# A change to a kernel

A Trainium2 kernel in Tile for eight cores. Each change is traced through the code before it is run; then its result is given, and at the end why.

## The inputs

From the reference program:

~~~python
kernel_name = 'mk_xattn_ffn_d1_seqx_r4_b64dce'
~~~

The reference program's inputs, by name, type and shape, before any split over the cores:

~~~text
x: bfloat16 [8, 512, 256]
ctx_1024: bfloat16 [8, 512, 256]
L0_xattn_Wq: bfloat16 [256, 256]
L0_xattn_bq: bfloat16 [256]
L0_xattn_Wk: bfloat16 [256, 256]
L0_xattn_bk: bfloat16 [256]
L0_xattn_Wv: bfloat16 [256, 256]
L0_xattn_bv: bfloat16 [256]
L0_xattn_Wo: bfloat16 [256, 256]
L0_xattn_bo: bfloat16 [256]
L0_ffn_W1: bfloat16 [8, 1024, 256]
L0_ffn_b1: bfloat16 [8, 1024]
L0_ffn_W2: bfloat16 [8, 256, 1024]
L0_ffn_b2: bfloat16 [8, 256]
~~~

## The kernel

This version passes the check below.

~~~python
from concourse import bass, mybir
from concourse.replica_groups import get_cc_xor_peer_info
BF = mybir.dt.bfloat16
F32 = mybir.dt.float32
I32 = mybir.dt.int32
ACTF = mybir.ActivationFunctionType
ALU = mybir.AluOpType
AX = mybir.AxisListType
ET = mybir.EngineType
NH, HD, S, D, DI = 16, 16, 512, 256, 1024
KT = 4
NC = 4
LN_EPS = 1e-5
HP = HD + 1
SAFE_SQ = (4.0 * 60.0) ** 2
IF_SLOT = 10
def input_shard_spec():
    cores = ("core_a", "core_b", "hbm")
    return {
        "x": (cores, None, None),
        "ctx_1024": (cores, None, None),
        "L0_ffn_W1": (cores, None, None),
        "L0_ffn_b1": (cores, None),
        "L0_ffn_W2": (cores, None, None),
        "L0_ffn_b2": (cores, None),
    }
def _unit_groups():
    return [list(range(u, min(u + 3, NC * NH))) for u in range(0, NC * NH, 3)]
def kernel(tc, ins, outs):
    nc = tc.nc
    out = outs[0]
    x_d, ctx_d = ins["x"], ins["ctx_1024"]
    wq_d, wk_d, wv_d, wo_d = (ins["L0_xattn_W" + k] for k in "qkvo")
    bq_d, bk_d, bv_d, bo_d = (ins["L0_xattn_b" + k] for k in "qkvo")
    w1_d, b1_d, w2_d, b2_d = (ins["L0_ffn_" + k] for k in ("W1", "b1", "W2", "b2"))
    PE, ACT, DVE, POOL, SP = ET.PE, ET.Activation, ET.DVE, ET.Pool, ET.SP
    with (
        tc.sbuf_pool(name="sb", bufs=1) as sb,
        tc.sbuf_pool(name="wk", bufs=2) as wk,
        tc.psum_pool(name="ps", bufs=1) as ps,
    ):
        recv = [sb.tile([128, 7, D], BF, name=f"recv{c}") for c in range(NC)]
        osb = [sb.tile([128, D], BF, name=f"osb{c}") for c in range(NC)]
        P = [ps.tile([128, 512], F32, name=f"p{k}", offset=2048 * k) for k in range(6)]
        pv = ps.tile([128, 512], F32, name="pv", offset=2048 * 6)
        m0 = ps.tile([128, 512], F32, name="m0", offset=2048 * 7)
        scB = ps.tile([128, 3, 512], F32, name="scB", offset=0)
        scA = ps.tile([128, 3, 512], F32, name="scA", offset=2048 * 3)
        sc = [scB, scA]
        def bf(t):
            return t.bitcast(BF)
        ctxn = sb.tile([128, KT, D], BF, name="ctxn")
        xn_nat = sb.tile([128, NC, D], BF, name="xn_nat")
        wqn = sb.tile([128, 2, D], BF, name="wqn")
        wkn = sb.tile([128, 2, D], BF, name="wkn")
        wvn = sb.tile([128, 2, D], BF, name="wvn")
        won = sb.tile([128, 2, D], BF, name="won")
        w1n = sb.tile([128, 8, D], BF, name="w1n")
        w2n = sb.tile([128, 2, DI], BF, name="w2n")
        brow = sb.tile([12, 128], BF, name="brow")
        b1r = sb.tile([128, DI], BF, name="b1r")
        bvr = sb.tile([128, D], BF, name="bvr")
        ident = sb.tile([128, 128], BF, name="ident")
        zer = sb.tile([128, 512], BF, name="zer")
        wkT = sb.tile([128, 2, NH, 32], BF, name="wkT")
        wqT = sb.tile([128, 2, NH, 32], BF, name="wqT")
        v_aug = sb.tile([128, KT, NH, HP], BF, name="v_aug")
        nhalf = sb.tile([128, NC], F32, name="nhalf")
        blk = sb.tile([128, 4], BF, name="blk")
        xv = x_d[0].rearrange("(p t) d -> p t d", t=NC)
        w3 = lambda w: w[:, :].rearrange("(o p) d -> p o d", p=128)
        browp = brow[:].rearrange("r (j e) -> r j e", e=32)
        nc.sync.dma_start(out=xn_nat[:, 0, :], in_=xv[:, 0, :])
        nc.scalar.dma_start(out=wkn[:], in_=w3(wk_d))
        nc.sync.dma_start(out=ctxn[:], in_=ctx_d[0].rearrange("(p t) d -> p t d", t=KT))
        nc.vector.memset(zer[:], 0.0)
        nc.vector.memset(brow[:], 0.0)
        nc.gpsimd.memset(ident[:], 0.0)
        nc.gpsimd.affine_select(
            out=ident[:], in_=ident[:], compare_op=ALU.not_equal, fill=1.0, base=0,
            pattern=[[-1, 128]], channel_multiplier=1,
        )
        nc.vector.memset(browp[0:4, :, HD : HD + 1], 1.0)
        nc.sync.dma_start(out=wqn[:], in_=w3(wq_d))
        nc.scalar.dma_start(out=browp[0:4, :, 0:HD], in_=bk_d[:].rearrange("(g j d) -> g j d", j=4, d=HD))
        nc.sync.dma_start(out=browp[4:8, :, 0:HD], in_=bq_d[:].rearrange("(g j d) -> g j d", j=4, d=HD))
        nc.vector.memset(wkT[:, 0, :, :], 0.0)
        nc.vector.memset(wkT[:, 1, :, :], 0.0)
        nc.vector.memset(wqT[:, 0, :, :], 0.0)
        nc.vector.memset(wqT[:, 1, :, :], 0.0)
        nc.gpsimd.memset(nhalf[:], -0.5)
        nc.sync.dma_start(out=wvn[:], in_=w3(wv_d))
        nc.sync.dma_start(out=xn_nat[:, 1:NC, :], in_=xv[:, 1:NC, :])
        nc.sync.dma_start(out=brow[8:10, :], in_=bo_d[:].rearrange("(k p) -> k p", p=128))
        nc.sync.dma_start(out=brow[10:12, :], in_=b2_d[0].rearrange("(k p) -> k p", p=128))
        nc.sync.dma_start(out=w2n[:], in_=w2_d[0].rearrange("(o p) d -> p o d", p=128))
        nc.sync.dma_start(out=won[:], in_=w3(wo_d))
        nc.sync.dma_start(out=w1n[:], in_=w1_d[0].rearrange("(k p) d -> p k d", p=128))
        nc.sync.dma_start(out=b1r[:], in_=b1_d[0:1, :].to_broadcast([128, DI]))
        nc.sync.dma_start(out=bvr[:], in_=bv_d[:].rearrange("(a d) -> a d", a=1).to_broadcast([128, D]))
        ctxT = sb.tile([128, 2, S], BF, name="ctxT")
        qT = sb.tile([128, NC, 4, 128], BF, name="qT")
        kT = sb.tile([128, 4, S], BF, name="kT")
        bcol = sb.tile([128, 12], F32, name="bcol")
        mv1 = sb.tile([128, NC, 2], F32, name="mv1")
        ve1 = sb.tile([128, NC], F32, name="ve1")
        rs1 = sb.tile([128, NC], F32, name="rs1")
        xln = sb.tile([128, NC, D], BF, name="xln")
        xT = sb.tile([128, NC, 2, 128], BF, name="xT")
        xbT = sb.tile([128, NC, 2, 128], BF, name="xbT")
        wvT = sb.tile([128, 2, D], BF, name="wvT")
        w2T = sb.tile([128, 8, D], BF, name="w2T")
        weff = sb.tile([128, 2, D], BF, name="weff")
        cen = sb.tile([128, 256], BF, name="cen")
        wg = sb.tile([128, 2, 512], BF, name="wg")
        ri = sb.tile([128, 2, 512], BF, name="ri")
        bop = sb.tile([128, 2], F32, name="bop")
        beffb = sb.tile([128, 4, 128], BF, name="beffb")
        beff = sb.tile([128, D], F32, name="beff")
        ksq = sb.tile([128, 4, S], BF, name="ksq")
        qsq = sb.tile([128, 4, S], BF, name="qsq")
        sq = sb.tile([128, 2, 128], BF, name="sq")
        pb1 = sb.tile([128, 2, DI], F32, name="pb1")
        pbv = sb.tile([128, 2, D], F32, name="pbv")
        bcs = sb.tile([128, 4], F32, name="bcs")
        bob = sb.tile([128, D], F32, name="bob")
        xb = sb.tile([128, NC - 1, D], F32, name="xb")
        def tr(dst, src):
            p = src.shape[0]
            nc.tensor.transpose(dst, src, ident[0:p, 0:p])
        def ln1_stats(c):
            st = wk.tile([128, 6], F32, name="st1")
            nc.vector.bn_stats(st[:], xn_nat[:, c, :])
            nc.vector.bn_aggr(mv1[:, c, :], st[:])
        def ln1_rstd(c0, c1):
            nc.vector.tensor_scalar(ve1[:, c0:c1], mv1[:, c0:c1, 1], LN_EPS, None, op0=ALU.add)
            nc.gpsimd.tensor_tensor(rs1[:, c0:c1], ve1[:, c0:c1], nhalf[:, c0:c1], op=ALU.pow)
        def ln1_apply(c, eng):
            eng.tensor_scalar(
                xln[:, c, :], xn_nat[:, c, :], mv1[:, c, 0:1], rs1[:, c : c + 1],
                op0=ALU.subtract, op1=ALU.mult,
            )
        def k_project(g, bank, act=False):
            for kb in range(2):
                nc.tensor.matmul(
                    bank, wkT[:, kb, 4 * g : 4 * g + 4, :].rearrange("p h d -> p (h d)"),
                    ctxT[:, kb, :], start=kb == 0, stop=kb == 1,
                )
            if act:
                nc.scalar.activation(kT[:, g, :], bank, ACTF.Identity, bias=bcol[:, g : g + 1])
            else:
                nc.vector.tensor_scalar(kT[:, g, :], bank, bcol[:, g : g + 1], None, op0=ALU.add)
        def q_mms(c, g, bank):
            for kb in range(2):
                nc.tensor.matmul(
                    bank[:, g * 128 : (g + 1) * 128],
                    wqT[:, kb, 4 * g : 4 * g + 4, :].rearrange("p h d -> p (h d)"),
                    xT[:, c, kb, :], start=kb == 0, stop=kb == 1,
                )
        def q_evac(c, g0, g1, bank):
            nc.vector.tensor_tensor(
                qT[:, c, g0:g1, :], bank[:, g0 * 128 : g1 * 128].rearrange("p (g t) -> p g t", t=128),
                bcol[:, 4 + g0 : 4 + g1].unsqueeze(2).to_broadcast([128, g1 - g0, 128]), op=ALU.add,
            )
        def q_project(c, bank):
            for g in range(4):
                q_mms(c, g, bank)
            q_evac(c, 0, 4, bank)
        groups = _unit_groups()
        NG = len(groups)
        exu = sb.tile([128, 45, 512], BF, name="exu")
        ex = [exu[:, gr[0] % 45 : gr[0] % 45 + len(gr), :] for gr in groups]
        def scores(i):
            for kt in range(KT):
                for s, u in enumerate(groups[i]):
                    c, h = divmod(u, NH)
                    g, j = divmod(h, 4)
                    r = slice(32 * j, 32 * j + HP)
                    nc.tensor.matmul(
                        sc[i % 2][:, s, kt * 128 : (kt + 1) * 128],
                        kT[r, g, kt * 128 : (kt + 1) * 128], qT[r, c, g, :],
                        start=True, stop=True,
                    )
        def expo(i):
            n = len(groups[i])
            nc.scalar.activation(ex[i], sc[i % 2][:, 0:n, :], ACTF.Exp, scale=0.25)
        group_of = {u: (i, s) for i, gr in enumerate(groups) for s, u in enumerate(gr)}
        cn = [sb.tile([128, NH, HD], BF, name=f"cn{c}") for c in range(NC)]
        pvb = [pv] * NC
        def pv_unit(u):
            c, h = divmod(u, NH)
            i, s = group_of[u]
            for kt in range(KT):
                nc.tensor.matmul(
                    pvb[c][:, h * HP : (h + 1) * HP],
                    ex[i][:, s, kt * 128 : (kt + 1) * 128], v_aug[:, kt, h, :],
                    start=kt == 0, stop=kt == KT - 1,
                )
        def norm(c, h0, h1):
            rc = wk.tile([128, NH], F32, name="rc")
            pvv = pvb[c][:, 0 : NH * HP].rearrange("p (h d) -> p h d", d=HP)
            nc.vector.reciprocal(rc[:, h0:h1], pvv[:, h0:h1, HD])
            nc.vector.tensor_tensor(
                cn[c][:, h0:h1, :], pvv[:, h0:h1, 0:HD],
                rc[:, h0:h1].unsqueeze(2).to_broadcast([128, h1 - h0, HD]), op=ALU.mult,
            )
        def warm(n, bank):
            for _ in range(n):
                nc.tensor.matmul(bank, zer[:, 0:128], zer[:], start=True, stop=True)
        man = tc.manual_schedule(engines={PE, ACT, DVE, POOL})
        man.__enter__()
        warm(6, P[3][:])
        ln1_stats(0)
        ln1_rstd(0, 1)
        ct = [bf(P[0][:])[:, 0:512], bf(P[1][:])[:, 0:512]]
        for kb in range(2):
            for t in range(KT):
                tr(ct[kb][:, t * 128 : (t + 1) * 128], ctxn[:, t, kb * 128 : (kb + 1) * 128])
            nc.scalar.copy(ctxT[:, kb, :], ct[kb])
        def w_tr(dst, wn, o):
            for kb in range(2):
                tr(dst[:, kb * 128 : (kb + 1) * 128], wn[:, o, kb * 128 : (kb + 1) * 128])
        def w_evac(dst, o, src):
            nc.vector.tensor_copy(
                dst[:, :, 8 * o : 8 * o + 8, 0:HD], src.rearrange("p (k h d) -> p k h d", k=2, d=HD)
            )
        ln1_apply(0, nc.vector)
        wk_ps, wq_ps = bf(P[2][:]), bf(pv[:])
        w_tr(wk_ps[:, 0:256], wkn, 0)
        w_evac(wkT, 0, wk_ps[:, 0:256])
        xt_ps = bf(m0[:])
        for kb in range(2):
            tr(xt_ps[:, kb * 128 : (kb + 1) * 128], xln[:, 0, kb * 128 : (kb + 1) * 128])
        nc.vector.tensor_copy(xT[:, 0, :, :], xt_ps[:, 0:256].rearrange("p (k t) -> p k t", k=2))
        w_tr(wq_ps[:, 0:256], wqn, 0)
        w_evac(wqT, 0, wq_ps[:, 0:256])
        b_ps = bf(P[2][:])[:, 0:8]
        tr(b_ps, brow[0:8, :])
        nc.scalar.copy(bcol[:, 0:8], b_ps)
        for half, bank in ((0, P[4]), (1, P[5])):
            for kb in range(2):
                nc.tensor.matmul(
                    bank[:, 0:256], wkT[:, kb, 0:4, :].rearrange("p h d -> p (h d)"),
                    ctxT[:, kb, half * 256 : (half + 1) * 256], start=kb == 0, stop=kb == 1,
                )
        q_mms(0, 0, m0[:])
        nc.scalar.activation(kT[:, 0, 0:256], P[4][:, 0:256], ACTF.Identity, bias=bcol[:, 0:1])
        q_evac(0, 0, 1, m0[:])
        nc.scalar.activation(kT[:, 0, 256:512], P[5][:, 0:256], ACTF.Identity, bias=bcol[:, 0:1])
        k_project(1, P[3][:], act=True)
        q_mms(0, 1, pv[:])
        q_evac(0, 1, 2, pv[:])
        p1 = bf(P[4][:])
        w_tr(p1[:, 0:256], wkn, 1)
        w_tr(p1[:, 256:512], wqn, 1)
        w_evac(wkT, 1, p1[:, 0:256])
        w_evac(wqT, 1, p1[:, 256:512])
        outv = out[:, :, :].rearrange("b (p t) d -> t p b d", t=NC)
        def gather(cc, c):
            for arm in tc.SwitchCoreId([ET.Pool, ET.SP]):
                rank = arm.logical % 8
                if rank == 0:
                    total = 0
                    for r in range(1, 8):
                        base = (arm.logical % 128) + r
                        total += get_cc_xor_peer_info(base, r, node_id_4=arm.node_id_4).peer_dma_mask.bit_count()
                    nc.sync.dma_start(out=outv[c, :, 0, :], in_=osb[c][:])
                    if c == 0:
                        cc.wait_entry_barrier(synchronizes=[r[:] for r in recv])
                    cc.wait_inc(cc.sems[c], total, acquire=[recv[c][:]])
                    nc.sync.dma_start(out=outv[c, :, 1:8, :], in_=recv[c][:])
                else:
                    peer = get_cc_xor_peer_info(arm.logical % 128, rank, node_id_4=arm.node_id_4)
                    cc.remote_dma(
                        recv[c][:, rank - 1, :], osb[c][:], remote_sem=cc.sems[c],
                        pid=peer.peer_pid, routing_id=peer.peer_routing_id,
                        dma_engine_mask=peer.peer_dma_mask,
                    )
        def j_fill(n):
            return lambda b: warm(n, b[:])
        def j_wv(b):
            p = bf(b[:])
            for kb in range(2):
                for o in range(2):
                    tr(p[:, kb * 256 + o * 128 : kb * 256 + (o + 1) * 128], wvn[:, o, kb * 128 : (kb + 1) * 128])
            nc.vector.tensor_copy(wvT[:], p[:, 0:512].rearrange("p (k d) -> p k d", k=2))
        def j_v(half):
            def f(b):
                for t2 in range(2):
                    t = half * 2 + t2
                    for kb in range(2):
                        nc.tensor.matmul(
                            b[:, t2 * 256 : (t2 + 1) * 256], ctxT[:, kb, t * 128 : (t + 1) * 128], wvT[:, kb, :],
                            start=kb == 0, stop=kb == 1,
                        )
                nc.vector.tensor_copy(
                    v_aug[:, half * 2 : half * 2 + 2, :, 0:HD],
                    b[:].rearrange("p (t h d) -> p t h d", t=2, d=HD),
                )
            return f
        def j_k(g):
            return lambda b: k_project(g, b[:])
        def j_q0(b):
            q_mms(0, 2, b[:])
            q_mms(0, 3, b[:])
            q_evac(0, 2, 4, b[:])
        def j_stats(c):
            return lambda b: ln1_stats(c)
        def j_rstd(c0, c1):
            return lambda b: ln1_rstd(c0, c1)
        def j_xt(c0, c1):
            def f(b):
                p = bf(b[:])
                for c in range(c0, c1):
                    ln1_apply(c, nc.vector)
                for c in range(c0, c1):
                    for kb in range(2):
                        k = (c - c0) * 2 + kb
                        tr(p[:, k * 128 : (k + 1) * 128], xln[:, c, kb * 128 : (kb + 1) * 128])
                nc.vector.tensor_copy(
                    xT[:, c0:c1, :, :],
                    p[:, 0 : (c1 - c0) * 256].rearrange("p (c k t) -> p c k t", c=c1 - c0, k=2),
                )
            return f
        def j_q(c):
            return lambda b: q_project(c, b[:])
        def j_w2(kh):
            def f(b):
                p = bf(b[:])
                for k in range(4):
                    for o in range(2):
                        kk = kh * 4 + k
                        tr(p[:, k * 256 + o * 128 : k * 256 + (o + 1) * 128], w2n[:, o, kk * 128 : (kk + 1) * 128])
                for k2 in range(2):
                    nc.vector.tensor_copy(
                        w2T[:, kh * 4 + 2 * k2 : kh * 4 + 2 * k2 + 2, :],
                        p[:, k2 * 512 : (k2 + 1) * 512].rearrange("p (k d) -> p k d", k=2),
                    )
            return f
        def j_weff(ib):
            def f(b):
                for k in range(8):
                    nc.tensor.matmul(
                        b[:, ib * 256 : (ib + 1) * 256], w1n[:, k, ib * 128 : (ib + 1) * 128],
                        w2T[:, k, :], start=k == 0, stop=k == 7,
                    )
                if ib == 1:
                    nc.vector.tensor_copy(weff[:], b[:].rearrange("p (k d) -> p k d", k=2))
            return f
        def j_wc(b):
            for ib in range(2):
                for kb in range(2):
                    nc.tensor.matmul(
                        b[:, ib * 256 : (ib + 1) * 256], cen[:, (kb != ib) * 128 : (kb != ib) * 128 + 128],
                        weff[:, kb, :], start=kb == 0, stop=kb == 1,
                    )
            nc.vector.tensor_copy(ri[:, :, 256:512], b[:].rearrange("p (k d) -> p k d", k=2))
        def j_wo(b):
            p = bf(b[:])
            for kb in range(2):
                for o in range(2):
                    tr(p[:, kb * 256 + o * 128 : kb * 256 + (o + 1) * 128], won[:, o, kb * 128 : (kb + 1) * 128])
            nc.vector.tensor_copy(wg[:, :, 0:256], p[:, 0:512].rearrange("p (k d) -> p k d", k=2))
        def j_g(b):
            for ib in range(2):
                for mk in range(2):
                    nc.tensor.matmul(
                        b[:, ib * 256 : (ib + 1) * 256], won[:, mk, ib * 128 : (ib + 1) * 128],
                        ri[:, mk, 256:512], start=mk == 0, stop=mk == 1,
                    )
            nc.vector.tensor_copy(wg[:, :, 256:512], b[:].rearrange("p (k d) -> p k d", k=2))
        def j_bias(b):
            for o in range(2):
                nc.gpsimd.tensor_tensor(pb1[:, o, :], w2n[:, o, :], b1r[:], op=ALU.mult)
                nc.gpsimd.tensor_tensor(pbv[:, o, :], won[:, o, :], bvr[:], op=ALU.mult)
        def j_bias2(b):
            nc.vector.tensor_reduce(bcs[:, 2:4], pb1[:], axis=AX.X, op=ALU.add)
            nc.vector.tensor_reduce(bcs[:, 0:2], pbv[:], axis=AX.X, op=ALU.add)
            nc.vector.tensor_tensor(bcs[:], bcs[:], bcol[:, 8:12], op=ALU.add)
            nc.vector.tensor_copy(bop[:], bcs[:, 0:2])
            nc.vector.tensor_copy(beffb[:], bcs[:].unsqueeze(2).to_broadcast([128, 4, 128]))
        def j_beff(b):
            for o in range(4):
                nc.tensor.matmul(b[:, o * 128 : (o + 1) * 128], beffb[:, o, :], ident[:], start=True, stop=True)
            nc.vector.tensor_copy(bob[:], b[:, 0:256])
            nc.vector.tensor_copy(beff[:], b[:, 256:512])
            nc.gpsimd.tensor_tensor(
                xb[:], xn_nat[:, 0 : NC - 1, :], bob[:].unsqueeze(1).to_broadcast([128, NC - 1, D]), op=ALU.add
            )
        def j_xbt(b):
            p = bf(b[:])
            for kb in range(2):
                for c in range(NC):
                    tr(p[:, (kb * NC + c) * 128 : (kb * NC + c + 1) * 128], xn_nat[:, c, kb * 128 : (kb + 1) * 128])
            for kb in range(2):
                nc.vector.tensor_scalar(
                    xbT[:, :, kb, :], p[:, kb * 512 : (kb + 1) * 512].rearrange("p (c t) -> p c t", c=NC),
                    bop[:, kb : kb + 1], None, op0=ALU.add,
                )
        flag = sb.tile([1, 1], I32, name="flag")
        nm = sb.tile([128, 2], BF, name="nm")
        def j_ksq(b):
            nc.gpsimd.tensor_tensor(ksq[:], kT[:], kT[:], op=ALU.mult)
        def j_qsq(c0, c1, eng):
            def f(b):
                q = qT[:, c0:c1].rearrange("p c g t -> p c (g t)")
                eng.tensor_tensor(qsq[:, c0:c1, :], q, q, op=ALU.mult)
            return f
        def j_mx(v, k):
            def f(b):
                mx = lambda o, a_, b_: nc.vector.tensor_tensor(o, a_, b_, op=ALU.max)
                mx(v[:, 0:2, :], v[:, 0:2, :], v[:, 2:4, :])
                mx(v[:, 0, :], v[:, 0, :], v[:, 1, :])
                mx(v[:, 0, 0:256], v[:, 0, 0:256], v[:, 0, 256:512])
                mx(sq[:, k, :], v[:, 0, 0:128], v[:, 0, 128:256])
            return f
        def j_bc(b):
            tr(bf(b[:])[:, 0:12], brow[:])
            nc.vector.tensor_copy(bcol[:, 8:12], bf(b[:])[:, 8:12])
        def j_n1(b):
            for a_ in range(2):
                nc.tensor.matmul(b[:, 4 * a_ : 4 * a_ + 4], sq[:, a_, :], blk[:], start=True, stop=True)
            nc.vector.tensor_reduce(
                nm[:], b[:, 0:8].rearrange("p (a n) -> p a n", a=2), axis=AX.X, op=ALU.max
            )
        def j_n2(b):
            p = bf(b[:])
            for a in range(2):
                tr(p[0:1, a * 128 : (a + 1) * 128], nm[:, a : a + 1])
            n2 = wk.tile([1, 2], F32, name="n2")
            nc.vector.tensor_reduce(
                n2[:], p[0:1, 0:256].rearrange("p (a n) -> p a n", a=2), axis=AX.X, op=ALU.max
            )
            nc.vector.tensor_scalar(
                flag[:], n2[:, 0:1], n2[:, 1:2], SAFE_SQ, op0=ALU.mult, op1=ALU.is_gt
            )
        def t_tr(c, kb, b):
            tr(b[:, kb * 128 : (kb + 1) * 128],
               cn[c][:, 8 * kb : 8 * kb + 8, :].rearrange("p h d -> p (h d)"))
        cT = [sb.tile([128, 2, 128], BF, name=f"cT{c}") for c in range(NC)]
        def j_t1(c):
            def f(b):
                for kb in range(2):
                    t_tr(c, kb, bf(b[:]))
                nc.vector.tensor_copy(cT[c][:], bf(b[:])[:, 0:256].rearrange("p (k t) -> p k t", k=2))
            return f
        def t_stats(c, x2):
            st = wk.tile([128, 6], F32, name="st2")
            mv = wk.tile([128, 2], F32, name="mv2")
            rs = wk.tile([128, 1], F32, name="rs2")
            ve = wk.tile([128, 1], F32, name="ve2")
            nc.vector.bn_stats(st[:], x2)
            nc.vector.bn_aggr(mv[:], st[:])
            nc.vector.tensor_scalar(ve[:], mv[:, 1:2], LN_EPS, None, op0=ALU.add)
            nc.gpsimd.tensor_tensor(rs[:], ve[:], nhalf[:, 0:1], op=ALU.pow)
            return rs
        def t_out(c, b, x2):
            rs = t_stats(c, x2)
            x2b = wk.tile([128, D], F32, name="x2b")
            nc.vector.tensor_tensor(x2b[:], x2, beff[:], op=ALU.add)
            nc.vector.scalar_tensor_tensor(
                osb[c][:], b[:, 256:512], rs[:, 0:1], x2b[:], op0=ALU.mult, op1=ALU.add
            )
        def j_t2(c, cc):
            def f(b):
                for kb in range(2):
                    nc.tensor.matmul(b[:], cT[c][:, kb, :], wg[:, kb, :], start=kb == 0, stop=False)
                for kb in range(2):
                    nc.tensor.matmul(
                        b[:, 256:512], xbT[:, c, kb, :], ri[:, kb, 256:512], start=False, stop=kb == 1
                    )
                x2 = wk.tile([128, D], F32, name="x2")
                nc.vector.tensor_tensor(x2[:], b[:, 0:256], xb[:, c, :], op=ALU.add)
                t_out(c, b, x2[:])
                gather(cc, c)
            return f
        def row_max_shift():
            nmx = wk.tile([128, NH], F32, name="nmx")
            neg = sb.tile([128, NH, 32], BF, name="neg")
            nc.vector.memset(neg[:], 0.0)
            qs = sb.tile([128, 4, 128], BF, name="qs")
            with tc.For_i(0, NC, 1) as c:
                qc = qT[:, bass.ds(c, 1), :, :].rearrange("p c g t -> p (c g) t")
                nc.vector.tensor_copy(qs[:], qc)
                for h in range(NH):
                    g, j = divmod(h, 4)
                    r = slice(32 * j, 32 * j + HD)
                    bank = scA[:, h % 3, :]
                    nc.tensor.matmul(bank, qs[r, g, :], kT[r, g, :], start=True, stop=True)
                    nc.vector.tensor_reduce(nmx[:, h : h + 1], bank, axis=AX.X, op=ALU.max)
                nc.vector.tensor_scalar(neg[:, :, HD], nmx[:], -1.0, None, op0=ALU.mult)
                p = bf(scB[:, 0, :])
                for g in range(4):
                    tr(p[:, g * 128 : (g + 1) * 128], neg[:, 4 * g : 4 * g + 4, :].rearrange("p h d -> p (h d)"))
                nc.vector.tensor_tensor(qc, qs[:], p[:, 0:512].rearrange("p (g t) -> p g t", g=4), op=ALU.add)
        def redo(i):
            exv = exu[:, 0 : 2 * NH, :].rearrange("p (c g j) (b k q) -> p c g j b k q", c=2, g=4, b=2, k=2)
            ks = sb.tile([128, S], BF, name="ks")
            qs2 = sb.tile([128, 2, 128], BF, name="qs2")
            with tc.For_i(0, 4, 1) as g:
                nc.vector.tensor_copy(ks[:], kT[:, bass.ds(g, 1), :].rearrange("p a s -> p (a s)"))
                nc.vector.tensor_copy(qs2[:], qT[:, 0:2, bass.ds(g, 1), :].rearrange("p c a t -> p c (a t)"))
                for j in range(4):
                    r = slice(32 * j, 32 * j + HP)
                    pair = sc[j % 2][:, 0:2, :].rearrange("p b (k c q) -> p b k c q", k=2, c=2)
                    for kt in range(KT):
                        nc.tensor.matmul(
                            pair[:, kt // 2, kt % 2, :, :], ks[r, kt * 128 : (kt + 1) * 128],
                            qs2[r, :, :], start=True, stop=True,
                        )
                    for c in range(2):
                        nc.scalar.activation(
                            exv[:, c, bass.ds(g, 1), j, :, :, :].rearrange("p a b k q -> p (a b) k q"),
                            pair[:, :, :, c, :], ACTF.Exp, scale=0.25,
                        )
            for k in range(i + 1):
                if groups[k][-1] >= 2 * NH:
                    scores(k)
                    expo(k)
            scores(i + 1)
        with tc.collective(
            replica_groups=[list(range(8))], shared_outs=[r[:] for r in recv], sems=NC
        ) as cc:
            nc.vector.memset(v_aug[:, :, :, HD], 1.0)
            nc.gpsimd.memset(blk[:], 0.0)
            for j in range(4):
                nc.gpsimd.memset(blk[32 * j : 32 * j + HD, j : j + 1], 1.0)
            nc.gpsimd.memset(ri[:, :, 0:256], 0.0)
            for kb in range(2):
                nc.gpsimd.tensor_copy(ri[:, kb, kb * 128 : (kb + 1) * 128], ident[:])
            nc.gpsimd.memset(cen[:], -1.0 / D)
            nc.gpsimd.tensor_tensor(cen[:, 0:128], cen[:, 0:128], ident[:], op=ALU.add)
            jobs = {
                0: [(j_k(2), m0), (j_q0, pv), (j_stats(1), m0), (j_rstd(1, 2), m0)],
                1: [(j_xt(1, 2), m0), (j_k(3), pv), (j_fill(1), m0)],
                2: [(j_q(1), m0), (j_stats(2), m0), (j_stats(3), m0), (j_rstd(2, 4), m0), (j_wv, pv), (j_fill(1), m0)],
                3: [(j_xt(2, 4), m0), (j_v(0), pv), (j_ksq, m0), (j_qsq(0, 2, nc.gpsimd), m0)],
                4: [(j_q(2), m0), (j_v(1), pv)],
                5: [(j_q(3), m0), (j_qsq(2, 4, nc.vector), m0), (j_fill(2), pv)],
                6: [(j_w2(0), m0), (j_mx(ksq, 0), m0), (j_fill(1), pv)],
                7: [(j_w2(1), m0), (j_mx(qsq, 1), m0), (j_n1, pv), (j_bias, pv), (j_fill(1), pv)],
                8: [(j_weff(0), m0), (j_n2, pv), (j_bc, pv)],
                9: [(j_weff(1), m0)],
                10: [(j_wc, m0)],
                11: [(j_wo, m0), (j_bias2, pv)],
                12: [(j_g, m0)],
                13: [(j_beff, m0)],
                14: [(j_xbt, m0)],
                15: [(j_t1(0), m0)],
                16: [(j_t2(0, cc), m0)],
                17: [(j_t1(1), m0)],
                18: [(j_t2(1, cc), m0)],
                19: [(j_t1(2), m0)],
                20: [(j_t2(2, cc), m0)],
            }
            fills = {10: 1, 11: 1}
            done = {"u": 0}
            def pv_step(limit, most):
                n = 0
                while done["u"] < limit and n < most:
                    u = done["u"]
                    pv_unit(u)
                    n += 1
                    done["u"] += 1
                    if u % NH == NH - 1 and u < NC * NH - 1:
                        norm(u // NH, 0, NH)
                        break
            def upto(i):
                return groups[i][0] if i < NG else NC * NH
            scores(0)
            for i in range(NG - 1):
                expo(i)
                scores(i + 1)
                if i == IF_SLOT - 1:
                    v = nc.values_load(flag[0:1, 0:1], engines=[PE, ACT, DVE, POOL, SP], min_val=0, max_val=1)
                if i == IF_SLOT:
                    with tc.If(v > 0):
                        row_max_shift()
                        redo(i)
                for job, b in jobs.get(i, ()):
                    job(b)
                if i >= IF_SLOT:
                    pv_step(upto(i), 6)
                    for _ in range(fills.get(i, 2)):
                        nc.tensor.matmul(
                            pvb[done["u"] // NH][:, 272:512], zer[:, 0:128], zer[:, 0:240], start=True, stop=True
                        )
            L = NC - 1
            expo(NG - 1)
            lasth = upto(NG - 1) % NH
            pv_step(upto(NG - 1), 100)
            norm(L, 0, 8)
            t0 = bf(scB[:, 0, :]) if NG % 2 == 0 else bf(scA[:, 0, :])
            t_tr(L, 0, t0)
            nc.vector.tensor_copy(cT[L][:, 0, :], t0[:, 0:128])
            for kb in range(2):
                nc.tensor.matmul(m0[:], xbT[:, L, kb, :], ri[:, kb, :], start=kb == 0, stop=False)
            nc.tensor.matmul(m0[:], cT[L][:, 0, :], wg[:, 0, :], start=False, stop=False)
            norm(L, 8, lasth)
            pv_step(NC * NH, 100)
            norm(L, lasth, NH)
            t_tr(L, 1, t0)
            nc.vector.tensor_copy(cT[L][:, 1, :], t0[:, 128:256])
            nc.tensor.matmul(m0[:], cT[L][:, 1, :], wg[:, 1, :], start=False, stop=True)
            t_out(L, m0, m0[:, 0:256])
            gather(cc, L)
        man.__exit__(None, None, None)
~~~

## The check

Each version is built for the chip and then run in the instruction-level simulator with its race detector on. The run must end, and the outputs must be finite and agree with the reference within bounds. A version can fail by a data race, a semaphore race, a deadlock, NaN or inf, wrong values, a read of memory that it has not written, or a refusal by the build. The simulator fills memory that was never written with NaN and refuses most reads of bytes that still belong to an earlier tile. Tile gives a tile its slot at its first write; tiles of one tag take their slots in the order in which the code first writes them, while other ready work may be reordered; a deadlock over slots is found when the kernel is built.

## Change 1, to the kernel above

~~~diff
--- before.py
+++ after.py
@@ -121,7 +121,7 @@
         qsq = sb.tile([128, 4, S], BF, name="qsq")
         sq = sb.tile([128, 2, 128], BF, name="sq")
         pb1 = sb.tile([128, 2, DI], F32, name="pb1")
-        pbv = sb.tile([128, 2, D], F32, name="pbv")
+        pbs = sb.tile([128, 4, D], F32, name="pbs")
         bcs = sb.tile([128, 4], F32, name="bcs")
         bob = sb.tile([128, D], F32, name="bob")
         xb = sb.tile([128, NC - 1, D], F32, name="xb")
@@ -370,12 +370,15 @@
                     )
             nc.vector.tensor_copy(wg[:, :, 256:512], b[:].rearrange("p (k d) -> p k d", k=2))
         def j_bias(b):
+            add = lambda o, a_, b_: nc.gpsimd.tensor_tensor(o, a_, b_, op=ALU.add)
             for o in range(2):
                 nc.gpsimd.tensor_tensor(pb1[:, o, :], w2n[:, o, :], b1r[:], op=ALU.mult)
-                nc.gpsimd.tensor_tensor(pbv[:, o, :], won[:, o, :], bvr[:], op=ALU.mult)
+                nc.gpsimd.tensor_tensor(pbs[:, o, :], won[:, o, :], bvr[:], op=ALU.mult)
+            add(pb1[:, :, 0:512], pb1[:, :, 0:512], pb1[:, :, 512:1024])
+            add(pbs[:, 2:4, :], pb1[:, :, 0:256], pb1[:, :, 256:512])
+            add(pbs[:, :, 0:128], pbs[:, :, 0:128], pbs[:, :, 128:256])
         def j_bias2(b):
-            nc.vector.tensor_reduce(bcs[:, 2:4], pb1[:], axis=AX.X, op=ALU.add)
-            nc.vector.tensor_reduce(bcs[:, 0:2], pbv[:], axis=AX.X, op=ALU.add)
+            nc.vector.tensor_reduce(bcs[:], pbs[:, :, 0:128], axis=AX.X, op=ALU.add)
             nc.vector.tensor_tensor(bcs[:], bcs[:], bcol[:, 8:12], op=ALU.add)
             nc.vector.tensor_copy(bop[:], bcs[:, 0:2])
             nc.vector.tensor_copy(beffb[:], bcs[:].unsqueeze(2).to_broadcast([128, 4, 128]))
@@ -531,17 +534,18 @@
             nc.gpsimd.memset(cen[:], -1.0 / D)
             nc.gpsimd.tensor_tensor(cen[:, 0:128], cen[:, 0:128], ident[:], op=ALU.add)
             jobs = {
-                0: [(j_k(2), m0), (j_q0, pv), (j_stats(1), m0), (j_rstd(1, 2), m0)],
-                1: [(j_xt(1, 2), m0), (j_k(3), pv), (j_fill(1), m0)],
-                2: [(j_q(1), m0), (j_stats(2), m0), (j_stats(3), m0), (j_rstd(2, 4), m0), (j_wv, pv), (j_fill(1), m0)],
-                3: [(j_xt(2, 4), m0), (j_v(0), pv), (j_ksq, m0), (j_qsq(0, 2, nc.gpsimd), m0)],
-                4: [(j_q(2), m0), (j_v(1), pv)],
-                5: [(j_q(3), m0), (j_qsq(2, 4, nc.vector), m0), (j_fill(2), pv)],
-                6: [(j_w2(0), m0), (j_mx(ksq, 0), m0), (j_fill(1), pv)],
-                7: [(j_w2(1), m0), (j_mx(qsq, 1), m0), (j_n1, pv), (j_bias, pv), (j_fill(1), pv)],
-                8: [(j_weff(0), m0), (j_n2, pv), (j_bc, pv)],
-                9: [(j_weff(1), m0)],
-                10: [(j_wc, m0)],
+                -1: [(j_stats(1), m0), (j_stats(2), m0), (j_rstd(1, 3), m0)],
+                0: [(j_k(2), m0), (j_q0, pv), (j_fill(3), m0)],
+                1: [(j_xt(1, 2), m0), (j_k(3), pv), (j_stats(3), m0), (j_rstd(3, 4), m0), (j_fill(2), m0)],
+                2: [(j_q(1), m0), (j_xt(2, 4), pv), (j_fill(1), m0)],
+                3: [(j_q(2), m0), (j_wv, pv), (j_ksq, m0), (j_qsq(0, 2, nc.gpsimd), m0)],
+                4: [(j_q(3), m0), (j_v(0), pv)],
+                5: [(j_v(1), pv), (j_w2(0), m0), (j_qsq(2, 4, nc.vector), m0)],
+                6: [(j_w2(1), m0), (j_mx(ksq, 0), m0), (j_fill(1), pv)],
+                7: [(j_weff(0), m0), (j_mx(qsq, 1), m0), (j_bias, pv)],
+                8: [(j_n1, pv), (j_weff(1), m0)],
+                9: [(j_n2, pv), (j_wc, m0), (j_bc, pv)],
+                10: [(j_fill(1), m0)],
                 11: [(j_wo, m0), (j_bias2, pv)],
                 12: [(j_g, m0)],
                 13: [(j_beff, m0)],
@@ -553,7 +557,7 @@
                 19: [(j_t1(2), m0)],
                 20: [(j_t2(2, cc), m0)],
             }
-            fills = {10: 1, 11: 1}
+            fills = {16: 0, 18: 0, 20: 0}
             done = {"u": 0}
             def pv_step(limit, most):
                 n = 0
@@ -568,6 +572,8 @@
             def upto(i):
                 return groups[i][0] if i < NG else NC * NH
             scores(0)
+            for job, b in jobs[-1]:
+                job(b)
             for i in range(NG - 1):
                 expo(i)
                 scores(i + 1)
@@ -581,7 +587,7 @@
                     job(b)
                 if i >= IF_SLOT:
                     pv_step(upto(i), 6)
-                    for _ in range(fills.get(i, 2)):
+                    for _ in range(fills.get(i, 3)):
                         nc.tensor.matmul(
                             pvb[done["u"] // NH][:, 272:512], zer[:, 0:128], zer[:, 0:240], start=True, stop=True
                         )
~~~

### Trace

1. The diff, hunk by hunk.
   - SBUF tile `pbv` [128, 2, 256] F32 becomes `pbs` [128, 4, 256] F32, 2048 bytes more per partition.
   - `j_bias` writes `pbs[:, o, :]` and gains three `nc.gpsimd` adds over `pb1` and `pbs`. `j_bias2` makes one reduce of `pbs[:, :, 0:128]` into `bcs[:]`.
   - `jobs` gains key -1 and moves work among slots 0 to 10, on banks `m0` and `pv`.
   - `fills` becomes `{16: 0, 18: 0, 20: 0}`.
   - `jobs[-1]` is run after `scores(0)`.
   - The default filler count rises from 2 to 3, on `pv` columns 272:512.

2. Does any line still use the name `pbv`? Its uses were the declaration, the multiply in `j_bias` and the reduce in `j_bias2`; all three are replaced. The space grows by 2048 bytes. The big tiles (`exu` 46080, `recv` 14336, `pb1` 8192, and some thirty of 4096 or less) come to roughly 160 KiB, far from the 208 KiB usable.

3. Is the folded sum right? After the multiplies, `pb1[:, o, 0:1024]` holds the b1 products and `pbs[:, 0:2, 0:256]` the bv products. The first add makes 512 columns in `pb1[:, :, 0:512]`; its output coincides exactly with in0, and in1 is columns 512:1024, disjoint. The second writes `pbs[:, 2:4, 0:256]` from columns 0:256 and 256:512, shapes [128, 2, 256]. The third folds all four rows to 128 columns. The reduce gives [128, 4]: entries 0:2 from wo and bv, entries 2:4 from w2 and b1, as before. All four rows are written before the third add. The operands are F32 in SBUF, so GpSimd may take them. The Trainium skill's GPSIMD page warns that cores are not held back between Pool instructions when partitions cross cores; here each partition reads only itself, and the dependencies are on tracked tiles.

4. Layer norm order. `jobs[-1]` computes stats 1 and 2, then `ln1_rstd(1, 3)`, which reads `mv1[:, 1:3, 1]`; both are written. Slot 1 runs `j_xt(1, 2)`, then stats 3 and rstd(3, 4). Slot 2 runs `j_xt(2, 4)`, needing `rs1` 2 and 3, written in slots -1 and 1. `st1` has two slots and each tile is consumed by its own `bn_aggr`. Nothing is read early.

5. Projections against scores. Group k holds units 3k to 3k+2, and `scores(i + 1)` is traced ahead of the jobs of trip i.
   - Unit 8 (g=2) is in group 2, traced at i=1; `j_k(2)` and `j_q0` ran in slot 0.
   - Unit 12 is in group 4, traced at i=3; `j_k(3)` ran in slot 1.
   - Unit 16 (c=1) is in group 5, i=4; `j_q(1)` ran in slot 2.
   - Unit 32 is in group 10, i=9; `j_q(2)` ran in slot 3. Unit 48 is in group 16, i=15; `j_q(3)` ran in slot 4.
   All have their writers earlier.

6. Weights and banks. `j_wv` in slot 3 precedes `j_v(0)` in 4 and `j_v(1)` in 5. `j_w2` in 5 and 6 precedes `j_weff(0)` in 7. The latter fills `m0` columns 0:256; before `j_weff(1)` in slot 8 fills 256:512, does anything overwrite `m0`? `j_mx` uses no PSUM, `j_bias` none, `j_n1` uses `pv`. The second group's start=True clears written-bits over the bank but not data, and the first group is already closed, so the copy in `j_weff(1)` reads both halves whole. `j_wc` follows in 9, `j_wo` in 11, `j_g` in 12. `j_bc` writes `bcol[:, 8:12]` in 9, before `j_bias2` in 11.

7. The norm chain. `j_ksq` in 3 reads `kT` complete since slot 1. `j_qsq(0, 2)` in 3 follows `j_q(1)`; `j_qsq(2, 4)` in 5 follows `j_q(3)`. `j_mx(ksq, 0)` in 6, `j_mx(qsq, 1)` in 7 and `j_n1` in 8 (writes `nm`) are in order, and `j_n2` in 9 reads `nm`. `j_n2` ends by writing `flag[:]`, and that is its only writer.

8. Who reads `flag`? The loop body is, in order: `expo(i)`, `scores(i + 1)`, then
   `if i == IF_SLOT - 1:` `v = nc.values_load(flag[0:1, 0:1], ...)`,
   then the `If`, then `for job, b in jobs.get(i, ()): job(b)`. With `IF_SLOT = 10` the load is issued at i=9. Does `j_n2` come before it? In the old table it stood in slot 8, so it was traced at the end of trip 8, one trip earlier. In the new table it stands in slot 9, whose jobs are traced after the load in the same trip.

9. Could another line cover the early read? `flag = sb.tile([1, 1], I32, name="flag")` only declares it; no memset or DMA names it, and `jobs[-1]` does not touch it. `IF_SLOT` is not altered, nor is the load's place. Could scheduling put the write first? PE, ACT, DVE and POOL are under `manual_schedule`, and a read traced before a write gives a write-after-read dependency, which pushes `j_n2`'s write after the load. So five engines load four bytes that nothing has written, on every schedule. The tile has no first write at that point either.

10. The remaining places. Fillers: three matmuls of 240 columns on `pv` 272:512, while head results use 0:272; each `pv_unit` closes its group before a filler starts, so the cleared bits lose no open sum. At i=20 `done["u"]` is 60, index 3, in range. Slot 10's `j_fill(1)` on `m0` follows `j_wc`'s copy out, and `j_wo` overwrites it in 11. `pv` in 9 is free of head results, since `pv_step` starts at 10.

11. Weighing: the arithmetic, the banks and the other moved jobs hold. The one fault is certain: `values_load` at i=9 reads `flag` before `j_n2` has written it. It should show first as a read of unwritten memory, whether the builder notices a tile without a write or the simulator does; the printed lines favour the unwritten-read class over a generic refusal.

Verdict before the run: it reads memory that it has not written, or goes out of bounds (chance of passing: 3 in 100).

### Result

The version read memory that it had not written, or went out of bounds.

~~~text
concourse.bass_interp.WorkerFailure: Worker process crashed during simulation: 1 (exit code 1), 2 (exit code 1), 3 (exit code 1), 4 (exit code 1), 5 (exit code 1), 6 (exit code 1), 7 (exit code 1), 8 (exit code 1)
Worker 1 raised RuntimeError: Attempt to read data for sbuf tensor flag_254 (id: 65) accessed memory that's uninitialized
(The other workers' errors are in this exception's `raised`, and on stderr.)
~~~

## Why change 1 failed

Another version passed the same check. Against the failing version:

~~~diff
--- before.py
+++ after.py
@@ -13,7 +13,7 @@
 LN_EPS = 1e-5
 HP = HD + 1
 SAFE_SQ = (4.0 * 60.0) ** 2
-IF_SLOT = 10
+IF_SLOT = 11
 def input_shard_spec():
     cores = ("core_a", "core_b", "hbm")
     return {
@@ -545,19 +545,18 @@
                 7: [(j_weff(0), m0), (j_mx(qsq, 1), m0), (j_bias, pv)],
                 8: [(j_n1, pv), (j_weff(1), m0)],
                 9: [(j_n2, pv), (j_wc, m0), (j_bc, pv)],
-                10: [(j_fill(1), m0)],
-                11: [(j_wo, m0), (j_bias2, pv)],
-                12: [(j_g, m0)],
-                13: [(j_beff, m0)],
-                14: [(j_xbt, m0)],
-                15: [(j_t1(0), m0)],
-                16: [(j_t2(0, cc), m0)],
+                10: [(j_wo, m0)],
+                11: [(j_g, m0), (j_bias2, pv)],
+                12: [(j_beff, m0)],
+                13: [(j_xbt, m0)],
+                14: [(j_t1(0), m0)],
+                15: [(j_t2(0, cc), m0)],
                 17: [(j_t1(1), m0)],
                 18: [(j_t2(1, cc), m0)],
                 19: [(j_t1(2), m0)],
                 20: [(j_t2(2, cc), m0)],
             }
-            fills = {16: 0, 18: 0, 20: 0}
+            fills = {15: 0, 18: 0, 20: 0}
             done = {"u": 0}
             def pv_step(limit, most):
                 n = 0
@@ -569,6 +568,7 @@
                     if u % NH == NH - 1 and u < NC * NH - 1:
                         norm(u // NH, 0, NH)
                         break
+                return n
             def upto(i):
                 return groups[i][0] if i < NG else NC * NH
             scores(0)
@@ -583,14 +583,15 @@
                     with tc.If(v > 0):
                         row_max_shift()
                         redo(i)
+                left = 0
+                if i >= IF_SLOT:
+                    left = 6 - pv_step(upto(i), 6)
                 for job, b in jobs.get(i, ()):
                     job(b)
                 if i >= IF_SLOT:
-                    pv_step(upto(i), 6)
                     for _ in range(fills.get(i, 3)):
-                        nc.tensor.matmul(
-                            pvb[done["u"] // NH][:, 272:512], zer[:, 0:128], zer[:, 0:240], start=True, stop=True
-                        )
+                        nc.tensor.matmul(pv[:, 272:512], zer[:, 0:128], zer[:, 0:240], start=True, stop=True)
+                    pv_step(upto(i), left)
             L = NC - 1
             expo(NG - 1)
             lasth = upto(NG - 1) % NH
~~~

The trip for `i` traces `scores(i + 1)`, then the load under `if i == IF_SLOT - 1:`, and only afterwards the jobs of slot `i`. With `IF_SLOT = 10` the load `nc.values_load(flag[0:1, 0:1], ...)` falls in trip 9. The change moves `j_n2`, the only writer of `flag`, from slot 8 to slot 9, so the load precedes it. No memset or DMA writes `flag`, and PE, ACT, DVE and POOL are under `manual_schedule`, so no reordering brings the write forward. That is the message: sbuf tensor `flag_254` "accessed memory that's uninitialized". In the kernel that passed first, the slot 8 position protected the same load.

The deciding rule comes from the code order and the message: in a loop unrolled like this one, a read traced before its sole writer gets bytes nobody wrote, or bytes that still belong to an earlier tile.

The repair sets `IF_SLOT = 11`. The load then falls in trip 10 and the `tc.If(v > 0)` in trip 11, both after `j_n2` in trip 9. This cures the fault.

A chip would be harmed too (not run): the code branches on leftover bytes. The guard against large exponents could be skipped when needed, or the costly redo taken for nothing. No skill page describes what such bytes hold.

The trace in hindsight. The forecast was right; steps 8 and 9 decided it: the load is traced in trip 9 before that trip's jobs, and no other line writes `flag`. The result settles the doubt in step 11 whether builder or simulator speaks first: the simulator's workers raised it.

Step 2 is false in "some thirty of 4096 or less": the `sb` tiles besides `exu`, `recv` and `pb1` number about sixty, though their sum with the rest stays near 152 KiB, so the conclusion holds. No run of this version tests the later steps, since it stopped at the load.

To carry over. When jobs are moved among slots of a hand-ordered loop, check each value read at a fixed trip, such as a branch flag, against its only writer's new slot, and whether that trip's read comes before or after its jobs.
